# A change to a kernel

A Trainium2 kernel in raw Bass. Each change is traced through the code before it is run; then its result is given, and at the end why.

## The inputs

The reference program's inputs, by name, type and shape:

~~~text
x: float32 [1, 256, 256]
ctx_1024: float32 [1, 4096, 256]
mask_Bx1xS2_bk0: bool [1, 1, 4096]
mask_Bx1xSxS2_bf1: bool [1, 1, 256, 4096]
L0_xattn_W_out: float32 [256, 256]
L0_xattn_scale: float32 []
L0_xattn_log_C: float32 []
L0_attn_w_qkv: float32 [768, 256]
L0_attn_b_qkv: float32 [768]
L0_attn_qn_w: float32 [16]
L0_attn_kn_w: float32 [16]
L0_attn_w_proj: float32 [256, 256]
L0_attn_b_proj: float32 [256]
L0_ffn_weight: float32 [256, 256]
L1_xattn_Wq: float32 [256, 256]
L1_xattn_bq: float32 [256]
L1_xattn_Wk: float32 [256, 256]
L1_xattn_bk: float32 [256]
L1_xattn_Wv: float32 [256, 256]
L1_xattn_bv: float32 [256]
L1_xattn_Wo: float32 [256, 256]
L1_xattn_bo: float32 [256]
L1_attn_Wq: float32 [16, 64, 256]
L1_attn_bq: float32 [16, 64]
L1_attn_Wk: float32 [16, 64, 256]
L1_attn_bk: float32 [16, 64]
L1_attn_Wv: float32 [16, 64, 256]
L1_attn_bv: float32 [16, 64]
L1_attn_proj: float32 [1024, 256]
L1_ffn_g1: float32 [256]
L1_ffn_g2: float32 [256]
L1_ffn_Wq: float32 [256, 256]
L1_ffn_Wkc: float32 [64, 256]
L1_ffn_Wvc: float32 [64, 256]
L1_ffn_Wo: float32 [256, 256]
L1_ffn_Wr: float32 [8, 256]
L1_ffn_expert_bias: float32 [8]
L1_ffn_sW1: float32 [256, 256]
L1_ffn_sW2: float32 [256, 256]
L1_ffn_sW3: float32 [256, 256]
L1_ffn_eW1: float32 [8, 256, 256]
L1_ffn_eW2: float32 [8, 256, 256]
L1_ffn_eW3: float32 [8, 256, 256]
~~~

## The kernel

This version passes the check below. Parts that the changes do not touch are left out, as marked.

~~~python
from contextlib import ExitStack
import numpy as np
import concourse.bass as bass
from concourse import mybir
F32 = mybir.dt.float32
BF16 = mybir.dt.bfloat16
I32 = mybir.dt.int32
U8 = mybir.dt.uint8
ALU = mybir.AluOpType
ACT = mybir.ActivationFunctionType
AX = mybir.AxisListType
P = 128
S = 256
D = 256
S2 = 4096
H = 16
DH = D // H
QT = S // P
KT = D // P
NCH = S2 // P
UNIT_CH = NCH // 2
UNIT_KEYS = UNIT_CH * P
GROUP_CH = 4
GROUPS = UNIT_CH // GROUP_CH
PARTS = 3
MAXROW = 96
LOROW = MAXROW + PARTS
STACK = LOROW + DH
STACK0 = MAXROW + DH
KSPLIT = 1024
# ... lines 31 to 33 left out
E_DH = 64
# ... lines 35 to 47 left out
    def sb(self, name, shape, dt=F32):
        t = self.ctx.enter_context(self.nc.sbuf_tensor("sb_" + name, shape, dt))
        return t
    def sem(self, name):
        if name not in self.sems:
            self.sems[name] = self.ctx.enter_context(self.nc.semaphore(name))
        return self.sems[name]
class Order:
    def __init__(self, eng, sem, count):
        self.eng, self.sem, self.count = eng, sem, count
# ... lines 58 to 62 left out
def allocate(k):
    nc = k.nc
    k.kd0 = nc.dram_tensor("k_parts_l0", [8, P // DH, PARTS, DH, KSPLIT], BF16, kind="Internal").ap()
    k.kd1 = nc.dram_tensor("k_parts_l1", [H, PARTS * DH, S2], BF16, kind="Internal").ap()
    k.qd = nc.dram_tensor("q_parts", [2, PARTS, D, S], BF16, kind="Internal").ap()
    k.ps = k.ctx.enter_context(nc.psum_tensor("ps", [P, 8, 512], F32))
    k.x = k.sb("x", [P, QT, D])
    k.ident = k.sb("ident", [P, P])
    k.ident_bf = k.sb("ident_bf", [P, P], BF16)
    k.quad_sum = k.sb("quad_sum", [P, 32])
# ... lines 73 to 83 left out
    k.o_nat = k.sb("o_nat", [P, QT, D])
# ... lines 85 to 87 left out
    k.q_p = k.sb("q_p", [P, PARTS, KT, S], BF16)
    k.q_all = k.sb("q_all", [P, H, S], BF16)
    k.q_st = k.sb("q_st", [P, 2, S], BF16)
    k.k_st = k.sb("k_st", [P, 4, UNIT_KEYS], BF16)
# ... lines 92 to 94 left out
    k.probs = k.sb("probs", [P, 2, UNIT_KEYS // P, S])
    k.acc_sb = k.sb("acc_sb", [P, 2, S])
    k.rec = k.sb("rec", [P, 2, QT])
# ... lines 98 to 107 left out
    k.w1_o = k.sb("w1_o", [P, KT, D])
    k.b1_qo = k.sb("b1_qo", [P, 2, D])
    k.any_keep = k.sb("any_keep", [P, QT])
# ... lines 111 to 117 stand in the diff
    k.q_m = k.sb("q_m", [P, 2, S], BF16)
# ... lines 119 to 124 stand in the diff
    at = [0]
    def carve(n):
        at[0] += n
        return k.early[:, at[0] - n:at[0]]
# ... lines 129 to 156 left out
    k.inv = k.sb("inv", [P, 2 * H])
# ... lines 158 to 163 left out
    k.a_q = k.sb("a_q", [P, QT, D], BF16)
    k.a_qT = k.sb("a_qT", [P, KT, S], BF16)
    flat = lambda t, dims: t.rearrange(f"p {dims} -> p ({dims})")
# ... lines 167 to 172 stand in the diff
    k.kT_self = pf[:, 6144:6656].rearrange("p (t n) -> p t n", t=KT)
    k.v_self = pf[:, 6656:7680].rearrange("p (t h n) -> p t h n", t=KT, h=H)
    qa = flat(k.q_all[:, :, :], "h q").bitcast(F32)
# ... lines 176 to 178 left out
    k.e_kT = k.k_st[:, :, :].rearrange("p s n -> p (s n)").bitcast(F32)[:, 0:E_T * S].rearrange("p (t q) -> p t q", q=S)
# ... lines 180 to 243 left out
def store_q_parts(k, sp, layer):
    split, stored = k.sem("q_split"), k.sem("q_stored")
    sp.wait_ge(split, 1)
    for p in range(PARTS):
        sp.dma_start(k.qd[layer, p].rearrange("(t r) q -> r t q", t=KT), k.q_p[:, p]).then_inc(stored, 16)
Q_LOADS = 2 * PARTS + 1
def load_q_stack(k, sp, layer):
    stored, loaded = k.sem("q_stored"), k.sem("q_loaded")
    sp.wait_ge(stored, 16 * PARTS)
    rows = [(r * DH, r // 2) for r in range(2 * PARTS)] + [(LOROW, 0)]
    for row, p in rows:
        sp.dma_start(k.q_all[row:row + DH, :, :],
                     k.qd[layer, p].rearrange("(h d) q -> d h q", d=DH)).then_inc(loaded, 16)
    assert len(rows) == Q_LOADS
def load_k_unit(k, sp, kd, h, half, slot, loaded):
    ks = slice(half * UNIT_KEYS, (half + 1) * UNIT_KEYS)
    for r in range(PARTS):
        sp.dma_start(k.k_st[2 * DH * r:2 * DH * (r + 1), slot, :], kd[h, 0:2 * DH, ks]).then_inc(loaded, 16)
    sp.dma_start(k.k_st[LOROW:STACK, slot, :], kd[h, 2 * DH:3 * DH, ks]).then_inc(loaded, 16)
K_LOADS = PARTS + 1
def load_early_weights(k, sp):
# ... lines 265 to 267 left out
    sp.dma_start(k.b_qkv0[:, :], i["L0_attn_b_qkv"].unsqueeze(0).to_broadcast([P, 3 * D])).then_inc(w2, 16)
    sp.dma_start(k.b_proj0[:, :], i["L0_attn_b_proj"].unsqueeze(0).to_broadcast([P, D])).then_inc(w2, 16)
    sp.dma_start(k.w_qkn[:, 0, :], i["L0_attn_qn_w"].unsqueeze(0).to_broadcast([P, DH])).then_inc(w2, 16)
    sp.dma_start(k.w_qkn[:, 1, :], i["L0_attn_kn_w"].unsqueeze(0).to_broadcast([P, DH])).then_inc(w2, 16)
# ... lines 272 to 274 left out
    sp.dma_start(k.b1_qo[:, 0, :], i["L1_xattn_bq"].unsqueeze(0).to_broadcast([P, D])).then_inc(w2, 16)
    sp.dma_start(k.b1_qo[:, 1, :], i["L1_xattn_bo"].unsqueeze(0).to_broadcast([P, D])).then_inc(w2, 16)
    sp.dma_start(k.w_proj0[:, :, :], i["L0_attn_w_projT"].rearrange("(t p) n -> p t n", p=P)).then_inc(w2, 16)
W2_LOADS = 12
def load_ctx_pair(k, eng, n, loaded):
    eng.dma_start(k.v_pairs[:, n], k.i["ctx_by_pair"][:, n]).then_inc(loaded, 16)
# ... lines 281 to 283 left out
def load_block(k, eng, n, blk):
    eng.dma_start(blk[:, n % 3], k.i["ctxT_blocks"][n]).then_inc(k.sem(f"ctxT_in{n % 3}"), 16)
# ... lines 286 to 298 left out
def load_k0_unit(k, sp, unit, slot, loaded):
    rows = unit.rearrange("b s d n -> (s d) b n")
    dst = k.k_st[:, slot, :].rearrange("p (b n) -> p b n", n=KSPLIT)
    for r in range(PARTS):
        sp.dma_start(dst[2 * DH * r:2 * DH * (r + 1)], rows[0:2 * DH]).then_inc(loaded, 16)
    sp.dma_start(dst[MAXROW:STACK0], rows[2 * DH:3 * DH]).then_inc(loaded, 16)
# ... lines 305 to 316 left out
def stage_cross0(k):
    nc, i = k.nc, k.i
    probs = k.probs[:, :, :, :]
# ... lines 320 to 323 left out
    k_in = [k.sem(f"a_k_in{j}") for j in range(4)]
# ... lines 325 to 328 left out
    blk = late[:, PARTS * KSPLIT:2 * PARTS * KSPLIT].rearrange("p (b n) -> p b n", n=KSPLIT)
    def scores_bank(g):
        return k.ps[:, 2 * (g % 2):2 * (g % 2) + 2, :].rearrange("p b (c q) -> p (b c) q", q=S)
    def turned(n):
        return k.ps[0:STACK0, 6 + n % 2, :].bitcast(BF16)
# ... lines 334 to 343 left out
    with nc.Block() as block:
        @block.sync
        def _(sp):
# ... lines 347 to 364 left out
            def body(it, more):
                for j in range(4):
                    if more:
                        sp.wait_ge(s["scores"], it * 16 + 4 * (j + 1))
# ... lines 369 to 522 left out
        def _(pe):
            t = nc.tensor
            def turn(n):
                if n == 0:
                    pe.wait_ge(s["q_rows"], 2)
                if n >= 2:
                    pe.wait_ge(s["q_stack"], n - 1)
                for h in range(4):
                    if 4 * n + h < 2:
                        continue
                    for q in range(QT):
                        last = t.transpose(turned(n)[:, (h * QT + q) * P:(h * QT + q + 1) * P],
                                           k.q_rows[:, q * (H - 2) + 4 * n + h - 2, :], k.ident_bf[:, :])
                last.then_inc(s["q_turned"], 1)
            def qk(it, j, g, first):
                u = 4 * it + j
                if first and j == 0:
                    if g == 0:
                        pe.wait_ge(s["q_first"], 1)
                    if g % 2 == 0:
                        pe.wait_ge(first_in[g // 2], 16 * FIRST_LOADS)
                elif g == 0:
                    pe.wait_ge(k_in[j], 16 * K_LOADS * (it if j == 0 else it + 1))
                    if j % 2 == 0 and not first:
                        pe.wait_ge(s["staged"], u - 2)
                if not (first and j == 0 and g < 2):
                    pe.wait_ge(s["tanh"], 4 * u + g - 1)
                out = scores_bank(g)
                for c in range(GROUP_CH):
                    n = GROUP_CH * g + c
                    last = t.matmul(out[:, c, :], k.k_st[0:STACK0, j, n * P:(n + 1) * P], k.q_st[0:STACK0, j // 2, :],
                                    start=True, stop=True)
                last.then_inc(s["scores"], 1)
            def pv(it, j, c, first):
                b = j // 2
                if c == 0:
                    pe.wait_ge(s["exp"], 4 * it + j + 1)
                    if first:
                        if j == 0:
                            pe.wait_ge(s["keep"], 3)
                        pe.wait_ge(s["v_first"], 1 + b)
                    elif j % 2 == 0:
                        pe.wait_ge(s["o_read"], 2 * it + b - 1)
                for m in range(4):
                    ch = 4 * c + m
                    last = t.matmul(k.ps[32 * m:32 * m + 32, 4 + b, 0:S], k.v_st[:, b, (j % 2) * UNIT_CH + ch, :],
                                    probs[:, j % 2, ch, :], start=(j % 2 == 0 and c == 0), stop=(j % 2 == 1 and c == 3))
                if c == 3:
                    last.then_inc(s["pv"], 1)
            def sel(h, b):
                pe.wait_ge(s["acc_copied"], h + 1)
                for q in range(QT):
                    last = t.matmul(k.ps[:, 4 + b, S + 32 * q:S + 32 * (q + 1)], k.acc_sb[:, b, q * P:(q + 1) * P],
                                    k.quad_sum[:, :], start=True, stop=True)
                last.then_inc(s["sel"], 1)
            def project(it, j, first, second=False):
# ... lines 579 to 598 left out
                else:
                    for m in range(2):
                        ch = 2 * (j - 2) + m
# ... lines 602 to 650 left out
        def _(dve):
            v = nc.vector
            def split_k(it, j, first):
                n = 4 * it + j
                base = 6 * it + 3 * j
                src = k.ps[:, 6 + j, :]
# ... lines 657 to 690 left out
            def copy_acc(h, b):
                dve.wait_ge(s["pv"], 2 * h + 2)
                v.tensor_copy(k.acc_sb[:, b, :], k.ps[:, 4 + b, 0:S]).then_inc(s["acc_copied"], 1)
            def normalise(h, b):
                o = k.ps[:, 4 + b, S:S + 32 * QT].rearrange("p (q n) -> p q n", q=QT)
                dve.wait_ge(s["sel"], h + 1)
                v.reciprocal(k.rec[:, b, :], o[:, :, DH]).then_inc(s["rec"], 1)
                dve.wait_ge(s["rec"], h + 1)
                v.tensor_tensor(k.o_nat[:, :, bass.ds(h * DH, DH)], o[:, :, 0:DH],
                                k.rec[:, b, :].unsqueeze(2).to_broadcast([P, QT, DH]), ALU.mult).then_inc(s["o_read"], 1)
# ... lines 701 to 713 left out
            def turned_to_stack(n):
                h0 = 2 if n == 0 else 4 * n
                dve.wait_ge(s["q_turned"], n + 2)
                v.tensor_copy(k.q_all[0:STACK0, h0:4 * n + 4, :].rearrange("p h q -> p (h q)"),
                              turned(n)[:, (h0 - 4 * n) * S:4 * S]).then_inc(s["q_stack"], 1)
# ... lines 719 to 721 left out
            v.tensor_tensor(blk[:, 0], blk[:, 0], parts[:, 0, 0], ALU.subtract).then_inc(s["first_res"], 1)
# ... lines 723 to 727 left out
            v.tensor_tensor(parts[:, 0, 2], blk[:, 0], parts[:, 0, 1], ALU.subtract).then_inc(k.sem("k0_split"), 1)
# ... lines 729 to 772 left out
def keep_busy(k, n, bank, cols=2 * D):
    for _ in range(n):
        k.nc.tensor.matmul(k.ps[:, bank, 0:cols], k.ones_sq[:, :], k.w1_o[:, :, :].rearrange("p t n -> p (t n)")[:, 0:cols], start=True, stop=True)
def update_pe(k, pe, tag, src, n_k, w, turn, norm=True):
    if turn:
        transpose_rows(k, k.o_nat, 0, k.sem(tag + "_oT_ps"))
        keep_busy(k, 1, 3, D)
    pe.wait_ge(k.sem(tag + "_oT"), 1)
    rows_linear(k, src, n_k, w, None, 1, k.sem(tag + "_y"))
# ... lines 782 to 785 left out
def update_dve(k, dve, link, tag, bias, turn, norm=True):
# ... lines 787 to 800 left out
    def __init__(self, k, pairs, causal, q_of, k_of, v_of, out_of, scores, turned, interleave=1, joined=False):
# ... lines 802 to 804 left out
        self.scores, self.turned = scores, turned
# ... lines 806 to 812 left out
def small_pe(k, pe, a, ahead_of_values=None):
    t = k.nc.tensor
    s = {n: k.sem("small_" + n) for n in ("S", "exp", "pn", "PT", "PT_copied", "out")}
    def scores(n):
        heads, q = a.pairs[n]
        nk = a.tiles(q) * P
        if n >= 2:
            pe.wait_ge(s["exp"], 2 * (a.base + n - 1))
# ... lines 821 to 827 left out
    def turn(n):
        q = a.pairs[n][1]
        pe.wait_ge(s["pn"], 2 * (a.base + n + 1))
        if n >= 2:
            pe.wait_ge(s["PT_copied"], a.base + n - 1)
        for e in range(2):
            for c in range(a.tiles(q)):
                last = t.transpose(a.turned(n)[:, (2 * e + c) * P:(2 * e + c + 1) * P],
                                   k.sp_rows[:, n % 2, e, c * P:(c + 1) * P], k.ident[:, :])
        last.then_inc(s["PT"], 1)
# ... lines 838 to 859 left out
def small_act(k, act, a):
    sc = k.nc.scalar
    s = {n: k.sem("small_" + n) for n in ("max", "exp", "PT", "PT_copied", "out")}
    def copy_turned(n):
# ... lines 864 to 868 left out
        sc.activation(k.sp_T[:, n % 2, :].rearrange("p (e m) -> p e m", e=2)[:, :, 0:nk],
                      a.turned(n).rearrange("p (e m) -> p e m", e=2)[:, :, 0:nk], ACT.Copy).then_inc(s["PT_copied"], 1)
    for n, (_, q) in enumerate(a.pairs):
# ... lines 872 to 875 left out
        for e in range(2):
            sc.activation(k.sp_rows[:, n % 2, e, 0:nk], a.scores(n)[:, e, 0:nk], ACT.Exp,
                          bias=k.nmax[:, 2 * n + e:2 * n + e + 1],
                          accum_out=k.sums[:, 2 * n + e:2 * n + e + 1]).then_inc(s["exp"], 1)
# ... lines 880 to 882 left out
def small_dve(k, dve, a, beside=None):
    v = k.nc.vector
    s = {n: k.sem("small_" + n) for n in ("S", "max", "exp", "pn", "inv")}
    def row_max(n):
# ... lines 887 to 889 left out
        v.tensor_reduce(k.nmax[:, 2 * n:2 * n + 2], a.scores(n)[:, :, 0:nk], AX.X, ALU.max, negate=True).then_inc(s["max"], 1)
    row_max(0)
    row_max(1)
    for n, (_, q) in enumerate(a.pairs):
        nk = a.tiles(q) * P
        dve.wait_ge(s["exp"], 2 * (a.base + n + 1))
        v.reciprocal(k.inv[:, 2 * n:2 * n + 2], k.sums[:, 2 * n:2 * n + 2]).then_inc(s["inv"], 1)
        dve.wait_ge(s["inv"], a.base + n + 1)
        for e in range(2):
            v.tensor_scalar(k.sp_rows[:, n % 2, e, 0:nk], k.sp_rows[:, n % 2, e, 0:nk],
                            k.inv[:, 2 * n + e:2 * n + e + 1], None, ALU.mult).then_inc(s["pn"], 1)
# ... lines 901 to 904 left out
def stage_self0(k):
    nc = k.nc
    vec, sc, t = nc.vector, nc.scalar, nc.tensor
    quad = lambda h: slice(32 * (h // 2 % 4), 32 * (h // 2 % 4) + 32)
    half = lambda h: slice(64 * (h // 4 % 2), 64 * (h // 4 % 2) + 64)
    att = Small(k, [((h, h + 4), q) for h0 in (0, 2, 8, 10) for q in range(QT) for h in (h0, h0 + 1)], False,
                q_of=lambda h, q: k.q_four[half(h), h % 4, h // 8, q * P:(q + 1) * P],
                k_of=lambda h, nk: k.kT_self[half(h), h // 8, 0:nk],
                v_of=lambda h, c: k.v_self[:, c, h, :],
                out_of=lambda h, q, r: k.ps[quad(h), 4, h // 8 * S + q * P:h // 8 * S + (q + 1) * P],
                scores=lambda n: k.ps[:, 2 * (n % 2):2 * (n % 2) + 2, 0:S],
                turned=lambda n: k.ps[:, 6 + n % 2, :], joined=True)
    with nc.Block() as block:
        @block.sync
# ... lines 919 to 926 stand in the diff
        @block.gpsimd
        def _(pool):
# ... lines 929 to 931 left out
            for q in range(QT):
                pool.wait_ge(k.sem("b_qk_rows"), q + 1)
                heads = lambda a: a[:, q, :].rearrange("p (s h d) -> p s h d", s=2, d=DH)
                nc.gpsimd.tensor_tensor(heads(k.qk_w), heads(k.qk), k.w_qkn[:, :, :].unsqueeze(2).to_broadcast([P, 2, H, DH]),
# ... lines 936 to 974 left out
        def _(act):
# ... lines 976 to 980 left out
            for q in range(QT):
                act.wait_ge(k.sem("b_qk_rows"), q + 1)
                sc.activation(k.qk_sq[:, q, :], k.qk[:, q, :], ACT.Square).then_inc(k.sem("b_sq"), 1)
            mask_rows(1)
            act.wait_ge(k.sem("b_qkT"), 1)
            for e in range(2):
                sc.activation(k.q_four[:, e].rearrange("p c q -> p (c q)"), k.ps[:, 0, :], ACT.Copy, scale=k.four_mask[:, e:e + 1]).then_inc(k.sem("b_qkT_in"), 1)
            small_act(k, act, att)
        @block.vector
        def _(dve):
# ... lines 991 to 1005 left out
            for q in range(QT):
                dve.wait_ge(k.sem("b_qk"), q + 1)
                vec.tensor_tensor(k.qk[:, q, :], k.ps[:, 3 + q, :], k.b_qkv0[:, 0:2 * D], ALU.add).then_inc(k.sem("b_qk_rows"), 1)
# ... lines 1009 to 1019 left out
            vec.tensor_reduce(k.masked_f[:, :], k.mask_sum[:, :], AX.X, ALU.add).then_inc(k.sem("d_masked_sum"), 1)
            dve.wait_ge(k.sem("b_v"), 1)
            dve.wait_ge(k.sem("b_v_z"), 1)
            for e in range(2):
                of_par = lambda a: a.rearrange("p (j e d) -> p j e d", e=2, d=DH)[:, :, e, :]
                vec.tensor_tensor(k.v_self.rearrange("p t (j e) n -> p t j (e n)", e=2)[:, :, :, 48 * e:48 * e + DH],
                                  k.ps[:, 5, :].rearrange("p (t j e d) -> p t j e d", t=QT, e=2, d=DH)[:, :, :, e, :],
                                  of_par(k.b_qkv0[:, 2 * D:3 * D]).unsqueeze(1).to_broadcast([P, QT, H // 2, DH]), ALU.add).then_inc(k.sem("b_v_in"), 1)
# ... lines 1028 to 1038 left out
def split_rows1(vec, link, src, dst, done):
    n = dst.shape[1]
    pair = lambda m: dst[:, :, 2 * m * DH:2 * (m + 1) * DH].rearrange("p h (r c) -> p h r c", r=2)
    one = lambda m: dst[:, :, 2 * m * DH:2 * m * DH + DH]
    twice = src.unsqueeze(2).to_broadcast([P, n, 2, DH])
    link(vec.tensor_copy(pair(0), twice))
    link(vec.tensor_tensor(src, src, one(0), ALU.subtract))
    link(vec.tensor_copy(pair(1), twice))
    link(vec.tensor_tensor(src, src, one(1), ALU.subtract))
    link(vec.tensor_copy(dst[:, :, LOROW:STACK], one(0)))
# ... lines 1049 to 1078 stand in the diff
        body(0, True, False)
# ... lines 1080 to 1109 stand in the diff
            link = Order(pool, k.sem("pool_order"), k.pool_ordered).link
            link(g.memset(k.v_st[:, :, :, :], 0.0))
# ... lines 1112 to 1118 stand in the diff
            def m_parts(h, b):
                ops = 3 * h
                neg, res, out = k.m_neg[:, b], k.m_res[:, b], k.m_parts[:, b]
# ... lines 1122 to 1128 left out
                g.tensor_tensor(out[:, :, 2], res, out[:, :, 1], ALU.subtract).then_inc(s["m_parts"], 1)
# ... lines 1130 to 1133 left out
            m_parts(0, 0)
            m_parts(1, 1)
            pool.wait_ge(s["q_stack"], H // 4)
            with pool.Fori(1, H // 2) as it:
                stage(2 * it, 0, False)
                m_parts(2 * it, 0)
                stage(2 * it + 1, 1, False)
                m_parts(2 * it + 1, 1)
        @block.scalar
# ... lines 1143 to 1149 stand in the diff
                sc.activation(k.q_all[0:STACK, h0:4 * n + 4, :].rearrange("p h q -> p (h q)"), turned(n)[:, (h0 - 4 * n) * S:4 * S], ACT.Copy
# ... lines 1151 to 1176 stand in the diff
        @block.tensor
        def _(pe):
            t = nc.tensor
# ... lines 1180 to 1186 stand in the diff
                pe.wait_ge(s["copies"], 1)
                for h in range(4):
                    if 4 * n + h < 2:
                        continue
                    for q in range(QT):
                        last = t.transpose(turned(n)[:, (h * QT + q) * P:(h * QT + q + 1) * P],
                                           k.q_rows1[:, FIRST_ROWS + q * (H - 2) + 4 * n + h - 2, :], k.ident_bf[:, :])
                last.then_inc(s["q_turned"], 1)
# ... lines 1195 to 1251 stand in the diff
                        pe.wait_ge(s["acc_copied"], h)
                for m in range(GROUP_CH):
# ... lines 1254 to 1267 stand in the diff
                pe.wait_ge(k.sem("c_aq"), 1)
                o = k.ps[:, 2, :].bitcast(BF16)
                for q in range(QT):
                    for c in range(KT):
                        last = t.transpose(o[:, c * S + q * P:c * S + (q + 1) * P], k.a_q[:, q, c * P:(c + 1) * P], k.ident_bf[:, :])
# ... lines 1273 to 1280 left out
                keep_busy(k, 2, 6)
                pe.wait_ge(s["rows"], 1)
# ... lines 1283 to 1291 stand in the diff
                m_turn(0, 0, True)
                def body(it, first, last):
# ... lines 1294 to 1343 stand in the diff
                all_heads(True)
            with pe.Else():
                all_heads(False)
        @block.vector
        def _(dve):
            v = nc.vector
            link = Order(dve, k.sem("dve_order"), k.dve_ordered).link
# ... lines 1351 to 1367 stand in the diff
            dve.wait_ge(k.sem("c_xn0"), QT)
            link(v.tensor_reduce(k.a_scale[:, :], k.xn[:, :, :], AX.X, ALU.max, apply_absolute_value=True))
            link(v.tensor_scalar(k.a_scale[:, :], k.a_scale[:, :], 1e-8, None, ALU.add))
            link(v.reciprocal(k.a_inv[:, :], k.a_scale[:, :]))
# ... lines 1372 to 1395 left out
            for idx in range(n_m):
                m_read(0, 0, idx)
            m_all(0, 0)
            for idx in range(M_AHEAD):
# ... lines 1400 to 1416 stand in the diff
    for n, name in enumerate(("Wq", "Wk", "Wv")):
        sp.dma_start(k.e_w[:, n], i[f"L1_attn_{name}T"].rearrange("(t p) n -> p t n", p=P)).then_inc(done, 16)
# ... lines 1419 to 1421 left out
    sp.dma_start(k.e_bv, i["L1_attn_bv_row"].to_broadcast([P, 2 * E_T * E_DH])).then_inc(done, 16)
# ... lines 1423 to 1425 left out
    for half in range(2):
# ... lines 1427 to 1432 left out
    sp.dma_start(k.f_be, i["L1_ffn_expert_bias"].unsqueeze(0).to_broadcast([P, N_EXP])).then_inc(done, 16)
def rms_norm(k, dve, link, src, done):
# ... lines 1435 to 1440 left out
    for t in range(QT):
        v.tensor_scalar(k.xn[:, t, :], src[:, t, :], k.rs_y[:, t:t + 1], None, ALU.mult).then_inc(done, 1)
# ... lines 1443 to 1447 left out
def stage_self1(k):
    nc, i = k.nc, k.i
    v, sc, t = nc.vector, nc.scalar, nc.tensor
    by_two = lambda heads: [((h, h + 1), q) for h in range(0, heads, 2) for q in range(QT)]
    half = lambda h: slice(E_DH * (h % 2), E_DH * (h % 2) + E_DH)
    two_banks = lambda n: k.ps[:, 2 * (n % 2):2 * (n % 2) + 2, 0:S]
    turned = lambda n: k.ps[:, 6 + n % 2, :]
    causal = Small(k, by_two(2 * E_T), True,
# ... lines 1456 to 1459 left out
                   scores=two_banks, turned=turned, interleave=2)
    latent = Small(k, by_two(F_H), False,
# ... lines 1462 to 1465 left out
                   scores=two_banks, turned=turned)
# ... lines 1467 to 1478 left out
    with nc.Block() as block:
# ... lines 1480 to 1595 left out
        def _(act):
# ... lines 1597 to 1606 left out
            sc.activation(k.e_kT[:, 0, :], k.ps[:, 5, 0:S], ACT.Copy).then_inc(k.sem("f_qkv"), 1)
            act.wait_ge(k.sem("f_proj"), 3)
            sc.activation(k.f_v, k.ps[:, 6, 0:2 * E_DH].rearrange("p (t n) -> p t n", t=KT), ACT.Copy).then_inc(k.sem("f_qkv"), 1)
            small_act(k, act, latent)
            def gate(n):
# ... lines 1612 to 1614 left out
                sc.activation(k.f_tanh[:, n % 2, :], k.ps[:, n % 2, :], ACT.Tanh, scale=0.5).then_inc(k.sem("g_tanh"), 1)
# ... lines 1616 to 1623 left out
        def _(dve):
# ... lines 1625 to 1638 left out
            def copy_out(bank):
                dve.wait_ge(k.sem("small_out"), causal.base + 4 * (bank + 1))
                v.tensor_copy(k.e_oT.rearrange("p (b g) i c -> p b (g i c)", b=4)[:, bank, :], k.ps[:, 4 + bank % 2, :]).then_inc(k.sem("e_oT"), 1)
# ... lines 1642 to 1778 left out
~~~

## The check

Each version is built for the chip and then run in the instruction-level simulator with its race detector on. The run must end, and the outputs must be finite and agree with the reference within bounds. A version can fail by a data race, a semaphore race, a deadlock, NaN or inf, wrong values, a read of memory that it has not written, or a refusal by the build. The simulator fills memory that was never written with NaN and refuses most reads of bytes that still belong to an earlier tile.

## Change 1, to the kernel above

~~~diff
--- before.py
+++ after.py
@@ -111,7 +111,7 @@
     k.mask_sum = k.sb("mask_sum", [P, QT])
     k.masked_f = k.sb("masked_f", [P, 1])
     k.masked_i = k.sb("masked_i", [1, 1], I32)
-    k.m_blk = k.sb("m_blk", [P, 2, QT, S2 // 512])
+    k.m_blk = k.sb("m_blk", [P, 2, QT, S2 // 1024])
     k.m_neg = k.sb("m_neg", [P, 2, QT])
     k.m_res = k.sb("m_res", [P, 2, QT])
     k.m_parts = k.sb("m_parts", [P, 2, QT, PARTS], BF16)
@@ -119,6 +119,7 @@
     vf = k.v_rows[:, :, :].rearrange("p c d -> p (c d)")
     k.mask_bias = vf[:, 0:4096].bitcast(BF16).rearrange("p (t n) -> p t n", t=QT)
     k.q_rows1 = vf[:, 4096:6144].bitcast(BF16)[:, 0:QT * H * STACK].rearrange("p (h c) -> p h c", c=STACK)
+    k.k_m = vf[:, 4096:6144].bitcast(BF16).rearrange("p (b n) -> p b n", b=2)
     k.mask_u8 = vf[:, 4096:6144].bitcast(U8).rearrange("p (t n) -> p t n", t=QT)
     k.early = k.sb("early", [P, 8192])
     k.bias_rows = k.sb("bias_rows", [P, 4 * D])
@@ -167,6 +168,7 @@
     pf = flat(k.probs[:, :, :, :], "b c q")
     k.qk_w = pf[:, 0:1024].rearrange("p (t n) -> p t n", t=QT)
     k.q_four = pf[:, 1024:3072].rearrange("p (e c q) -> p e c q", e=4, c=KT)
+    k.o_raw = flat(k.q_p[:, :, :, :], "s t q").bitcast(F32)[:, 0:QT * H * (DH + 1)].rearrange("p (t h c) -> p t h c", t=QT, h=H)
     k.ones_bf = k.q_p.rearrange("p s t q -> p (s t q)")[MAXROW:LOROW, 0:1024]
     k.qk = pf[:, 4096:5120].rearrange("p (t n) -> p t n", t=QT)
     k.qk_sq = pf[:, 5120:6144].rearrange("p (t n) -> p t n", t=QT)
@@ -919,8 +921,8 @@
         def _(sp):
             sp.dma_start(k.mask_u8, k.i["mask_Bx1xSxS2_bf1"].rearrange("a b (t p) n -> p (a b t) n", p=P)).then_inc(k.sem("d_mask_in"), 16)
             for h in range(2):
-                for quarter in range(4):
-                    load_k1_quarter(k, sp, h, h, quarter, k.sem(f"d_k_in{h}{quarter}"))
+                for piece in range(3):
+                    load_k1_piece(k, sp, h, h, piece, k.sem(f"d_k_in{h}{piece}"))
             sp.dma_start(k.k_st[MAXROW:LOROW, :, :].rearrange("p s (a b) -> p (s a) b", b=1024),
                          k.ones_bf.unsqueeze(1).to_broadcast([PARTS, 8, 1024])).then_inc(k.sem("w2_in"), 16)
             sp.wait_ge(k.sem("w2_in"), 16 * (W2_LOADS + 1))
@@ -1049,30 +1051,34 @@
     vec.tensor_copy(pair(2), twice).then_inc(done, 1)
 K_LOADS1 = PARTS + 1
 QUARTER = S2 // 4
-def load_k1_quarter(k, sp, h, b, quarter, loaded):
-    src = k.kd1[h, :, quarter * QUARTER:(quarter + 1) * QUARTER]
-    dst = k.k_st[:, 2 * b + quarter // 2, quarter % 2 * QUARTER:(quarter % 2 + 1) * QUARTER]
+PIECES1 = ((0, QUARTER), (QUARTER, QUARTER), (UNIT_KEYS, UNIT_KEYS))
+def load_k1_piece(k, sp, h, b, piece, loaded):
+    key0, n = PIECES1[piece]
+    src = k.kd1[h, :, key0:key0 + n]
+    dst = k.k_st[:, 2 * b + key0 // UNIT_KEYS, key0 % UNIT_KEYS:key0 % UNIT_KEYS + n]
     for r in range(PARTS):
         sp.dma_start(dst[2 * DH * r:2 * DH * (r + 1), :], src[0:2 * DH, :]).then_inc(loaded, 16)
     sp.dma_start(dst[LOROW:STACK, :], src[2 * DH:3 * DH, :]).then_inc(loaded, 16)
 def stage_cross1(k):
     nc = k.nc
     groups = 2 * GROUPS
-    m_blocks = S2 // 512
-    n_m = QT * m_blocks
-    M_AHEAD = 4
-    ACC_BANK, M_BANK, M_BANKS = 4, 5, 3
-    SEL_TURN = n_m - M_AHEAD
+    units = 2 * groups
+    n_m = QT * S2 // 1024
+    M_AHEAD = 2
+    ACC_BANK, M_BANK, FIRST_BANK = 3, 4, 4
+    SCORE_BANKS = (0, 1, 2) * 5 + (0,)
+    TURN_BANK = 1
+    HALF_ROWS = 64
     FIRST_ROWS = 2 * QT
     q_rest = k.xn.rearrange("p t d -> p (t d)")[:, 0:QT * (H - 2) * DH].rearrange("p (h d) -> p h d", d=DH)
     probs = k.probs[:, :, :, :].rearrange("p b (g c) q -> p (b g) c q", c=GROUP_CH)
     s = {n: k.sem("d_" + n) for n in (
         "scores", "exp", "pv", "q_staged", "v_staged", "m_scores", "m_read", "m_neg", "m_ops", "m_parts",
         "m_turned", "m_rows", "acc_copied", "sel", "rec", "o_read", "rows", "copies", "q_turned", "q_first", "q_stack")}
-    k_in = [[k.sem(f"d_k_in{b}{n}") for n in range(4)] for b in range(2)]
+    k_in = [[k.sem(f"d_k_in{b}{n}") for n in range(3)] for b in range(2)]
     qm_in = [k.sem(f"d_qm_in{b}") for b in range(2)]
-    def scores_bank(g):
-        return k.ps[:, 2 * (g % 2):2 * (g % 2) + 2, :].rearrange("p b (c q) -> p (b c) q", q=S)
+    def scores_bank(u):
+        return k.ps[:, SCORE_BANKS[u], :].rearrange("p (c q) -> p c q", q=S)
     def turned(n):
         return k.ps[0:STACK, n, :].bitcast(BF16)
     def pairs_of_heads(eng, body):
@@ -1080,30 +1086,35 @@
         with eng.Fori(1, H // 2 - 1) as it:
             body(it, False, False)
         body(H // 2 - 1, False, True)
-    def m_bank(turn):
-        return M_BANK + turn % M_BANKS
-    def m_turn_of(idx):
-        return idx - M_AHEAD if idx >= M_AHEAD else SEL_TURN + 1 + idx
-    def m_beside(it, b, n0, n1, last):
-        if n1 <= n_m - M_AHEAD:
-            exists, head, idx0 = not (last and b == 1), ((it, 1) if b == 0 else (it + 1, 0)), M_AHEAD
+    sums_of_parts = k.ps[:, ACC_BANK, S:S + 32 * QT].rearrange("p (q n) -> p q n", q=QT)
+    def m_banks(idx):
+        return slice(M_BANK + 2 * (idx % 2), M_BANK + 2 * (idx % 2) + 2)
+    def m_beside(it, b, n, last):
+        if n < n_m - M_AHEAD:
+            exists, head, idx = not (last and b == 1), ((it, 1) if b == 0 else (it + 1, 0)), M_AHEAD + n
         else:
-            exists, head, idx0 = not last, (it + 1, b), M_AHEAD - n_m
-        return [(head[0], head[1], idx0 + n) for n in range(n0, n1)] if exists else []
+            exists, head, idx = not last, (it + 1, b), M_AHEAD + n - n_m
+        return (head[0], head[1], idx) if exists else None
     with nc.Block() as block:
         @block.sync
         def _(sp):
             def load_q(h, b):
-                sp.dma_start(k.q_m[0:MAXROW, b, :], k.q_all[0:MAXROW, h, :]).then_inc(qm_in[b], 16)
+                for row in (0, HALF_ROWS):
+                    sp.dma_start(k.q_m[row:row + HALF_ROWS, b, :], k.q_all[0:HALF_ROWS, h, :]).then_inc(qm_in[b], 16)
+            def load_k_m(h, b):
+                for row in (HALF_ROWS, HALF_ROWS + 2 * DH):
+                    sp.dma_start(k.k_m[row:row + 2 * DH, b, :], k.kd1[h, 0:2 * DH, UNIT_KEYS:S2]).then_inc(qm_in[b], 16)
             load_late_weights(k, sp)
             sp.wait_ge(s["q_stack"], H // 4)
             with sp.Fori(1, H // 2) as it:
                 for b in range(2):
                     sp.wait_ge(s["m_read"], n_m * 2 * it + n_m * (b - 1))
                     load_q(2 * it + b, b)
-                    for quarter in range(4):
-                        sp.wait_ge(s["scores"], 16 * it - 16 + 8 * b + 2 * (quarter + 1))
-                        load_k1_quarter(k, sp, 2 * it + b, b, quarter, k_in[b][quarter])
+                    for piece in range(3):
+                        sp.wait_ge(s["scores"], 2 * units * it - 2 * units + units * b + (4, 8, 16)[piece])
+                        load_k1_piece(k, sp, 2 * it + b, b, piece, k_in[b][piece])
+                        if piece == 0:
+                            load_k_m(2 * it + b, b)
         @block.gpsimd
         def _(pool):
             g = nc.gpsimd
@@ -1112,7 +1123,7 @@
             link(g.memset(k.v_st[:, :, :, DH], 1.0))
             def stage(h, b, fresh):
                 if not fresh:
-                    pool.wait_ge(s["scores"], groups * h - groups)
+                    pool.wait_ge(s["scores"], units * h - units)
                     g.tensor_copy(k.q_st[0:STACK, b, :], k.q_all[0:STACK, h, :]).then_inc(s["q_staged"], 1)
                     pool.wait_ge(s["pv"], groups * h - groups)
                 g.tensor_copy(k.v_st[:, b, :, 0:DH], k.v_proj[:, :, bass.ds(h * DH, DH)]).then_inc(s["v_staged"], 1)
@@ -1143,7 +1154,7 @@
         def _(act):
             sc = nc.scalar
             act.wait_ge(s["q_turned"], 1)
-            sc.activation(k.q_st[0:STACK, :, :].rearrange("p b q -> p (b q)"), turned(ACC_BANK)[:, 0:2 * S], ACT.Copy).then_inc(s["q_first"], 1)
+            sc.activation(k.q_st[0:STACK, :, :].rearrange("p b q -> p (b q)"), turned(FIRST_BANK)[:, 0:2 * S], ACT.Copy).then_inc(s["q_first"], 1)
             for n in range(H // 4):
                 h0 = 2 if n == 0 else 4 * n
                 act.wait_ge(s["q_turned"], n + 2)
@@ -1151,26 +1162,31 @@
                               ).then_inc(s["q_stack"], 1)
             def body(it, first, last):
                 for b in range(2):
-                    for g in range(groups):
-                        n = 16 * it + 8 * b + g
-                        act.wait_ge(s["scores"], n + 1)
-                        if not (first and b == 0):
-                            act.wait_ge(s["pv"], n - groups + 1)
-                        sc.activation(probs[:, g], scores_bank(g), ACT.Exp).then_inc(s["exp"], 1)
-                        if g == 0 and not (first and b == 0):
-                            copy_acc(2 * it + b - 1, 1 - b)
+                    h = 2 * it + b
+                    if not (first and b == 0):
+                        copy_acc(h - 1, 1 - b)
+                    for u in range(units):
+                        act.wait_ge(s["scores"], units * h + u + 1)
+                        if u % 2 == 0 and not (first and b == 0):
+                            act.wait_ge(s["pv"], groups * h - groups + u // 2 + 1)
+                        sc.activation(probs[:, u // 2, 2 * (u % 2):2 * (u % 2) + 2, :], scores_bank(u), ACT.Exp).then_inc(s["exp"], 1)
+                        if u == 6 and not (first and b == 0):
+                            copy_out(h - 1)
                     if not (last and b == 1):
-                        m_rows(2 * it + b + 1, 1 - b, first and b == 0)
+                        m_rows(h + 1, 1 - b, first and b == 0)
             def m_rows(h, b, fresh=False):
                 act.wait_ge(s["m_turned"], h + 1)
                 if fresh:
                     act.wait_ge(s["q_first"], 1)
                 else:
                     act.wait_ge(s["q_staged"], h - 1)
-                sc.activation(k.q_st[MAXROW:LOROW, b, :], k.ps[MAXROW:LOROW, 0, 0:S], ACT.Copy).then_inc(s["m_rows"], 1)
+                sc.activation(k.q_st[MAXROW:LOROW, b, :], k.ps[MAXROW:LOROW, TURN_BANK, 0:S], ACT.Copy).then_inc(s["m_rows"], 1)
             def copy_acc(h, b):
                 act.wait_ge(s["pv"], groups * h + groups)
                 sc.activation(k.acc_sb[:, b, :], k.ps[:, ACC_BANK, 0:S], ACT.Copy).then_inc(s["acc_copied"], 1)
+            def copy_out(h):
+                act.wait_ge(s["sel"], h + 1)
+                sc.activation(k.o_raw[:, :, bass.ds(h, 1), :], sums_of_parts[:, :, 0:DH + 1].unsqueeze(2), ACT.Copy).then_inc(s["o_read"], 1)
             m_rows(0, 0, True)
             pairs_of_heads(act, body)
             copy_acc(H - 1, 1)
@@ -1180,7 +1196,7 @@
             def turn_first():
                 for h in range(2):
                     for q in range(QT):
-                        last = t.transpose(turned(ACC_BANK)[:, (h * QT + q) * P:(h * QT + q + 1) * P],
+                        last = t.transpose(turned(FIRST_BANK)[:, (h * QT + q) * P:(h * QT + q + 1) * P],
                                            k.q_rows1[:, q * 2 + h, :], k.ident_bf[:, :])
                 last.then_inc(s["q_turned"], 1)
             def turn(n):
@@ -1195,57 +1211,60 @@
             def m_scores(it, b, idx, masked, first, begin=False):
                 h = 2 * it + b
                 blk, q = divmod(idx, QT)
-                quarter = idx // 4
+                fresh = first and h < 2
                 if idx == 0 and begin:
                     pe.wait_ge(s["q_first"], 1)
+                    pe.wait_ge(k_in[b][2], 16 * K_LOADS1)
                 elif idx == 0:
-                    pe.wait_ge(qm_in[b], 16 * it)
+                    pe.wait_ge(qm_in[b], 64 * it)
                 if idx % 4 == 0:
-                    pe.wait_ge(k_in[b][quarter], 16 * K_LOADS1 * (it + 1))
-                bank_before = {0: -2, 1: -1, 2: -3, 3: 0, 4: 2, 5: 3, 6: 1}.get(idx, idx - M_BANKS)
-                if idx == 2 and not begin and not (first and b == 0):
-                    pe.wait_ge(s["o_read"], h - 2)
-                elif not (begin and b == 0 and idx < 3):
-                    pe.wait_ge(s["m_read"], n_m * h + bank_before + 1)
-                o = k.ps[:, m_bank(m_turn_of(idx)), :]
-                key0 = (blk % (m_blocks // 2)) * 512
-                qs = k.q_st if first and h < 2 else k.q_m
-                last = t.matmul(o, qs[0:MAXROW, b, q * P:(q + 1) * P],
-                                k.k_st[0:MAXROW, 2 * b + blk // (m_blocks // 2), key0:key0 + 512], start=True, stop=not masked)
+                    pe.wait_ge(k_in[b][idx // 4], 16 * K_LOADS1 * (it + 1))
+                if not (begin and b == 0 and idx < 2):
+                    pe.wait_ge(s["m_read"], n_m * h + idx - 1)
+                out = k.ps[:, m_banks(idx), :]
+                key, qs = slice(blk * 512, (blk + 1) * 512), slice(q * P, (q + 1) * P)
+                if fresh:
+                    for half in range(2):
+                        last = t.matmul(out[:, half, :], k.q_st[0:MAXROW, b, qs], k.k_st[0:MAXROW, 2 * b + half, key],
+                                        start=True, stop=not masked)
+                else:
+                    t.matmul(out[:, 0, :], k.q_m[0:HALF_ROWS, b, qs], k.k_st[0:HALF_ROWS, 2 * b, key], start=True, stop=not masked)
+                    last = t.matmul(out[:, 1, :], k.q_m[HALF_ROWS:P, b, qs], k.k_m[HALF_ROWS:P, b, key], start=True, stop=not masked)
                 if masked:
-                    last = t.matmul(o, k.ident_bf[:, :], k.mask_bias[:, q, blk * 512:(blk + 1) * 512], start=False, stop=True)
+                    for half in range(2):
+                        key0 = half * UNIT_KEYS + blk * 512
+                        last = t.matmul(out[:, half, :], k.ident_bf[:, :], k.mask_bias[:, q, key0:key0 + 512], start=False, stop=True)
                 last.then_inc(s["m_scores"], 1)
             def m_turn(it, b, begin=False):
                 h = 2 * it + b
                 pe.wait_ge(s["m_parts"], h + 1)
                 if not begin:
-                    pe.wait_ge(s["exp"], groups * h - 1)
+                    pe.wait_ge(s["exp"], units * h - 2)
                 for q in range(QT):
-                    last = t.matmul(k.ps[MAXROW:LOROW, 0, q * P:(q + 1) * P], k.m_parts[:, b, q, :], k.ident_bf[:, :],
+                    last = t.matmul(k.ps[MAXROW:LOROW, TURN_BANK, q * P:(q + 1) * P], k.m_parts[:, b, q, :], k.ident_bf[:, :],
                                     start=True, stop=True)
                 last.then_inc(s["m_turned"], 1)
-            def qk(it, b, g, masked, first):
-                h, j = 2 * it + b, 2 * b + g // GROUPS
-                n = groups * h + g
-                if g == 0:
+            def qk(it, b, u, masked, first):
+                h, j = 2 * it + b, 2 * b + u // groups
+                if u == 0:
                     pe.wait_ge(s["m_rows"], h + 1)
-                if g % 2 == 0:
-                    pe.wait_ge(k_in[b][g // 2], 16 * K_LOADS1 * (it + 1))
-                if not (first and b == 0 and g < 2):
-                    pe.wait_ge(s["exp"], n - 1)
-                out = scores_bank(g)
-                for c in range(GROUP_CH):
-                    ch = GROUP_CH * (g % GROUPS) + c
+                if u in (0, 4, 8):
+                    pe.wait_ge(k_in[b][u // 4], 16 * K_LOADS1 * (it + 1))
+                if not (first and b == 0 and u < 3) and u != 1:
+                    pe.wait_ge(s["exp"], units * h + (u - 2 if u != 2 else -1) if u != 0 else units * h)
+                out = scores_bank(u)
+                for c in range(2):
+                    ch = 2 * (u % groups) + c
                     last = t.matmul(out[:, c, :], k.k_st[0:STACK, j, ch * P:(ch + 1) * P], k.q_st[0:STACK, b, :],
                                     start=True, stop=not masked)
                     if masked:
-                        ch = GROUP_CH * g + c
+                        ch = 2 * u + c
                         for q in range(QT):
                             last = t.matmul(out[:, c, q * P:(q + 1) * P], k.mask_bias[:, q, ch * P:(ch + 1) * P],
                                             k.ident_bf[:, :], start=False, stop=(q == QT - 1))
                 last.then_inc(s["scores"], 1)
             def pv(h, b, g, first):
-                pe.wait_ge(s["exp"], groups * h + g + 1)
+                pe.wait_ge(s["exp"], units * h + 2 * g + 2)
                 if g == 0:
                     pe.wait_ge(s["v_staged"], h + 1)
                     if not first:
@@ -1254,14 +1273,12 @@
                     last = t.matmul(k.ps[32 * m:32 * m + 32, ACC_BANK, 0:S], k.v_st[:, b, GROUP_CH * g + m, :], probs[:, g, m, :],
                                     start=(g == 0), stop=(g == groups - 1))
                 last.then_inc(s["pv"], 1)
-            def sel(h, b, m_read, o_read):
+            def sel(h, b, fresh):
                 pe.wait_ge(s["acc_copied"], h + 1)
-                pe.wait_ge(s["m_read"], m_read)
-                if o_read is not None:
-                    pe.wait_ge(s["o_read"], o_read)
+                if not fresh:
+                    pe.wait_ge(s["o_read"], h)
                 for q in range(QT):
-                    last = t.matmul(k.ps[:, m_bank(SEL_TURN), 32 * q:32 * (q + 1)], k.acc_sb[:, b, q * P:(q + 1) * P],
-                                    k.quad_sum[:, :], start=True, stop=True)
+                    last = t.matmul(sums_of_parts[:, q, :], k.acc_sb[:, b, q * P:(q + 1) * P], k.quad_sum[:, :], start=True, stop=True)
                 last.then_inc(s["sel"], 1)
             def all_heads(masked):
                 keep_busy(k, 4, 6, D)
@@ -1283,9 +1300,9 @@
                 turn_first()
                 for idx in range(n_m):
                     m_scores(0, 0, idx, masked, True, True)
-                    if idx in (10, 13):
-                        turn(2 * (idx // 3) - 6)
-                        turn(2 * (idx // 3) - 5)
+                    if idx in (4, 6):
+                        turn(idx - 4)
+                        turn(idx - 3)
                 for idx in range(M_AHEAD):
                     m_scores(0, 1, idx, masked, True, True)
                 pe.wait_ge(s["q_stack"], H // 4)
@@ -1294,50 +1311,53 @@
                     for b in range(2):
                         h = 2 * it + b
                         behind = not (first and b == 0)
-                        before = behind and not (first and b == 1)
-                        def m_some(n0, n1):
-                            for x in m_beside(it, b, n0, n1, last):
-                                m_scores(*x, masked, first)
+                        def m_next(n):
+                            at = m_beside(it, b, n, last)
+                            if at:
+                                m_scores(*at, masked, first)
+                        m_next(0)
+                        m_next(1)
                         if behind:
-                            pv(h - 1, 1 - b, groups - 2, not before)
-                            pv(h - 1, 1 - b, groups - 1, not before)
-                        m_some(0, 1)
+                            pv(h - 1, 1 - b, groups - 2, False)
+                        if behind:
+                            pv(h - 1, 1 - b, groups - 1, False)
                         qk(it, b, 0, masked, first)
-                        m_some(1, 4)
                         qk(it, b, 1, masked, first)
-                        m_some(4, 5)
                         qk(it, b, 2, masked, first)
-                        m_some(5, 6)
+                        m_next(2)
+                        if behind:
+                            sel(h - 1, 1 - b, first and b == 1)
+                        m_next(3)
+                        qk(it, b, 3, masked, first)
+                        qk(it, b, 4, masked, first)
+                        qk(it, b, 5, masked, first)
                         pv(h, b, 0, not behind)
                         pv(h, b, 1, not behind)
-                        m_some(6, 7)
-                        qk(it, b, 3, masked, first)
-                        m_some(7, 10)
-                        qk(it, b, 4, masked, first)
-                        m_some(10, 11)
-                        qk(it, b, 5, masked, first)
-                        m_some(11, 12)
+                        qk(it, b, 6, masked, first)
+                        m_next(4)
+                        m_next(5)
+                        qk(it, b, 7, masked, first)
+                        qk(it, b, 8, masked, first)
+                        qk(it, b, 9, masked, first)
                         pv(h, b, 2, not behind)
                         pv(h, b, 3, not behind)
-                        if behind:
-                            if last and b == 1:
-                                sel(h - 1, 1 - b, n_m * H, H - 2)
-                            else:
-                                sel(h - 1, 1 - b, n_m * (h + 1) + n_m - 2, None)
-                        m_some(12, 13)
-                        qk(it, b, 6, masked, first)
-                        m_some(13, 14)
-                        qk(it, b, 7, masked, first)
-                        m_some(14, 16)
+                        qk(it, b, 10, masked, first)
+                        qk(it, b, 11, masked, first)
+                        m_next(6)
+                        m_next(7)
+                        qk(it, b, 12, masked, first)
+                        qk(it, b, 13, masked, first)
                         pv(h, b, 4, not behind)
                         pv(h, b, 5, not behind)
+                        qk(it, b, 14, masked, first)
+                        qk(it, b, 15, masked, first)
                         if not (last and b == 1):
                             m_turn(*((it, 1) if b == 0 else (it + 1, 0)))
                 pairs_of_heads(pe, body)
                 for g in range(groups - 2, groups):
                     pv(H - 1, 1, g, False)
                 keep_busy(k, 1, 2, D)
-                sel(H - 1, 1, n_m * H, H - 1)
+                sel(H - 1, 1, False)
                 keep_busy(k, 1, 2, D)
             masked = pe.value_load(k.masked_i[0:1, 0:1], min_val=0, max_val=1)
             with pe.If(masked):
@@ -1351,17 +1371,25 @@
             def m_read(h, b, idx):
                 blk, q = divmod(idx, QT)
                 dve.wait_ge(s["m_scores"], n_m * h + idx + 1)
-                v.tensor_reduce(k.m_blk[:, b, q, blk:blk + 1], k.ps[:, m_bank(m_turn_of(idx)), :], AX.X, ALU.max).then_inc(s["m_read"], 1)
+                v.tensor_reduce(k.m_blk[:, b, q, blk:blk + 1], k.ps[:, m_banks(idx), :].rearrange("p b n -> p (b n)"), AX.X, ALU.max
+                                ).then_inc(s["m_read"], 1)
             def m_all(h, b):
                 dve.wait_ge(s["m_read"], n_m * h + n_m)
                 v.tensor_reduce(k.m_neg[:, b], k.m_blk[:, b], AX.X, ALU.max, negate=True).then_inc(s["m_neg"], 1)
-            def normalise(h, b):
-                o = k.ps[:, m_bank(SEL_TURN), 0:32 * QT].rearrange("p (q n) -> p q n", q=QT)
-                dve.wait_ge(s["sel"], h + 1)
-                v.reciprocal(k.rec[:, b, :], o[:, :, DH]).then_inc(s["rec"], 1)
-                dve.wait_ge(s["rec"], h + 1)
-                v.tensor_tensor(k.o_nat[:, :, bass.ds(h * DH, DH)], o[:, :, 0:DH],
-                                k.rec[:, b, :].unsqueeze(2).to_broadcast([P, QT, DH]), ALU.mult).then_inc(s["o_read"], 1)
+            def normalise():
+                inv = k.inv[:, :].rearrange("p (t h) -> p t h", t=QT)
+                dve.wait_ge(s["o_read"], H - 1)
+                v.reciprocal(inv[:, :, 0:H - 1], k.o_raw[:, :, 0:H - 1, DH]).then_inc(s["rec"], 1)
+                dve.wait_ge(s["rec"], 1)
+                for q in range(QT):
+                    v.tensor_tensor(k.o_nat[:, q, 0:(H - 1) * DH].rearrange("p (h d) -> p h d", d=DH), k.o_raw[:, q, 0:H - 1, 0:DH],
+                                    inv[:, q, 0:H - 1].unsqueeze(2).to_broadcast([P, H - 1, DH]), ALU.mult)
+            def normalise_last():
+                dve.wait_ge(s["sel"], H)
+                v.reciprocal(k.rec[:, 1, :], sums_of_parts[:, :, DH]).then_inc(s["rec"], 1)
+                dve.wait_ge(s["rec"], 2)
+                v.tensor_tensor(k.o_nat[:, :, (H - 1) * DH:D], sums_of_parts[:, :, 0:DH],
+                                k.rec[:, 1, :].unsqueeze(2).to_broadcast([P, QT, DH]), ALU.mult)
             dve.wait_ge(k.sem("b_y"), 1)
             link(v.tensor_tensor(k.x[:, :, :].rearrange("p t d -> p (t d)"), k.x[:, :, :].rearrange("p t d -> p (t d)"), k.ps[:, 1, :], ALU.add))
             layer_norm(k, dve, link, k.x, k.xn, k.sem("c_xn0"))
@@ -1400,17 +1428,15 @@
                 m_read(1, 1, idx)
             def body(it, first, last):
                 for b in range(2):
-                    h = 2 * it + b
-                    for mit, mb, idx in m_beside(it, b, 0, SEL_TURN, last):
-                        m_read(2 * mit + mb, mb, idx)
-                        if idx == n_m - 1:
-                            m_all(2 * mit + mb, mb)
-                    if not (first and b == 0):
-                        normalise(h - 1, 1 - b)
-                    for mit, mb, idx in m_beside(it, b, SEL_TURN, n_m, last):
-                        m_read(2 * mit + mb, mb, idx)
+                    for n in range(n_m):
+                        at = m_beside(it, b, n, last)
+                        if at:
+                            m_read(2 * at[0] + at[1], at[1], at[2])
+                            if at[2] == n_m - 1:
+                                m_all(2 * at[0] + at[1], at[1])
             pairs_of_heads(dve, body)
-            normalise(H - 1, 1)
+            normalise()
+            normalise_last()
 def load_late_weights(k, sp):
     i = k.i
     done = k.sem("e_w_in")
~~~

### Trace

1. Hunks in order.
- `m_blk`: last dim 8 → 4.
- New `k_m` on `vf[:, 4096:6144]`, bf16 [P, 2, 2048], the same bytes as `q_rows1` and `mask_u8`.
- New `o_raw` on `q_p` as fp32, 544 elements.
- `stage_self0`: 3 pieces per head, semaphores `d_k_in{h}{piece}`.
- `load_k1_piece`: 1024, 1024, 2048 keys. Constants: groups 8, units 16, n_m 8, M_AHEAD 2, ACC_BANK 3, m banks 4–5/6–7, score banks 0,1,2, TURN_BANK 1, FIRST_BANK 4.
- SP: `load_q` two DMAs, `load_k_m` two DMAs, all on `qm_in[b]`.
- Pool: `scores` wait in units.
- ACT: 16 exps per head, `copy_acc` first, `copy_out` at u = 6, `m_rows` from bank 1.
- PE: `turn_first`, `m_scores`, `m_turn`, `qk`, `pv`, `sel`, body order.
- DVE: two-bank reduce, `normalise` moved to the end.

2. Shapes. `o_raw` needs 2·16·17 = 544 of 3·2·256/2 = 768 words. `inv` is [P, 32] = QT·H. Piece 2 goes to slot 2b+1, columns 0:2048. `scores_bank(u)` is [P, 2, 256], one bank. `blk` runs 0..3, matching `m_blk`. All fit.

3. `qm_in[b]`. Four DMAs of 16 per trip give 64·it, the value of `pe.wait_ge(qm_in[b], 64 * it)`. The next trip's loads sit behind `m_read ≥ n_m·(h−1)`, which needs head h−2's `m_scores`, so no later increment meets an earlier wait. `k_in[b][piece]` rises 64 per head; reloads wait for `scores ≥ 16(h−2) + 4, 8, 16`, after the qk's that waited on the earlier value.

4. Aliasing of `k_m` over `q_rows1`. First write: it = 1, after `sp.wait_ge(s["q_stack"], H // 4)`. Each `q_stack` increment follows `q_turned ≥ n+2`, so all transposes reading `q_rows1` are done. Rewrites for head h follow `m_read ≥ 8(h−1)`, which covers head h−2's matmuls.

5. Score banks. Bank of u: 0,1,2,…,u=15 → 0. For u ≥ 3 the wait `exp ≥ 16h+u−2` means exp(u−3) is done, same bank. For u = 0, `exp ≥ 16h` covers exp(15) of h−1, bank 0, and everything earlier, so u = 1 needs no exp wait; u = 2 waits `16h−1`, exp(14), bank 2. `m_turn` for h writes bank 1 after `exp ≥ 16h−2`, exp(13), the last user of bank 1. `qk(…,1)` follows `m_rows ≥ h+1` at u = 0, so ACT's read of the turn is done.

6. Can the streams block each other? ACT at head h: `copy_acc(h−1)` waits `pv ≥ 8h`; PE issues pv(h−1, 6), (h−1, 7), needing `exp ≥ 16h`, done before. `m_rows(h)` ran at the end of head h−1 after `m_turn`, which needs `m_parts ≥ h+1`; idx 7 of head h was issued at `m_next(5)`. `sel(h−1)` needs `acc_copied ≥ h` and `o_read ≥ h−1`, from `copy_out(h−2)` a head earlier. exp waits `pv ≥ 8h−8+u//2+1 ≤ 8h`. SP for head h+2 waits `m_read ≥ 8(h+1)` (head h, done during h−1) and `scores ≥ 16h+4`; PE needs `qm_in` and `k_in[b][0]` at `m_next(6)` of head h, after qk 11. `k_in[b][1]` (scores 16h+8) is needed at idx 4. No cycle.

7. Bank 3 now holds the accumulator (columns 0:256) and `sums_of_parts` (256:320). The Trainium skill, "PSUM — Partial Sum Buffer", states that two engines on the same bank × quadrant at once collide even on disjoint columns, and that a `first_mm` clears the bank's bits. Accesses at head h ≥ 1:
- ACT `copy_acc(h−1)` reads 0:256 after `pv ≥ 8h`.
- PE `sel(h−1)` writes 256:320 after `acc_copied ≥ h`; issued before pv(h, 0), whose `start=True` reopens the group, so no open group loses its bits.
- PE pv(h, 0) writes 0:256 in all four quadrants, after `exp ≥ 16h+2`; pv(h, 1) after `16h+4`.
- ACT `copy_out(h−1)` reads 256:320, all partitions, after exp(6) and `sel ≥ h`.

8. Is `copy_out(h−1)` ordered with pv(h, 0) and pv(h, 1)? PE order: sel, m_next(3), qk3, qk4, qk5, pv0, pv1, qk6. ACT's exp(6) waits `scores ≥ 16h+7`, incremented by qk6's last matmul. That skill page states that MATMULs start and complete in program order, so pv0 and pv1 are complete. `copy_out` is queued behind that wait on ACT. This side closes.

9. Is it ordered with pv(h, 2), the next writer of bank 3? pv(h, 2) waits `exp ≥ 16h + 2·2 + 2 = 16h+6`, exp(5) only. It is issued after qk7, qk8, qk9; qk9 waits `exp ≥ 16h+7`, which is exp(6) complete. For h = 1: qk9 waits exp ≥ 23, pv2 waits exp ≥ 22. `copy_out` is issued after exp(6), so that increment says nothing about it. No `o_read` wait that covers `copy_out(h−1)` stands before pv2: the one in `sel(h−1)` asks only for `o_read ≥ h−1`, which is `copy_out(h−2)`, and the `g == 0` block does not apply for g = 2. pv(h, 3) waits `16h+8`, exp(7), which comes after `copy_out` on ACT, but pv2 precedes it. So after exp(6) completes, ACT reads bank 3 columns 256:320 while PE runs qk9 (two matmuls) and then writes bank 3 columns 0:256, with no semaphore between. The bytes are disjoint, the bank and quadrants are the same: a PSUM bank conflict, unordered at every head from 1 to 15.

10. Does the printed `stage_cross0` share this layout safely? There `normalise` reads bank 4+b columns S.., and pv of the next user waits `o_read ≥ 2·it+b−1` before writing. That wait keeps reader and writer apart; the new code has no counterpart.

11. m banks. idx waits `m_read ≥ 8h+idx−1`, the read of idx−2, same pair. Bank 4 first holds `turned(FIRST_BANK)`; idx 0 waits `q_first ≥ 1`. `turn(0..3)` uses banks 0–3; `q_stack ≥ 4` precedes the body. The two row-tile matmuls write different banks. Fresh path reads slot 2b+1 behind the new `k_in[b][2]` wait. With `first` and h = 2 (`m_next(6)` at b = 0) the `k_m` path is used, loaded at it = 1.

12. `k_st` slot 2b reload against `m_scores` reads: behind the `m_read` wait at the top of the trip. Rows: `q_m[0:64]` and `[64:128]` hold parts 0,0,1,1; `k_m` rows hold parts 0,1,0,1, as `k_st[0:64]`. The maximum omits the third q part, a small shift that cancels in the normalisation.

13. `o_raw` heads 0..14 are written by `copy_out`; `normalise` waits `o_read ≥ 15`. `normalise_last` reads bank 3 after `sel ≥ 16`; `sel(15)` waited `o_read ≥ 15`. The removed `o_read` increments on `o_nat` writes are replaced by nothing printed; the later reader's lines are left out. Whether the `ones_bf` DMA from `q_p` is done before `o_raw` is written rests on the `w2_in` wait in the earlier stage, which covers it.

14. Weighing. Counts agree, no deadlock was found, and values look right. The one open pair is `copy_out(h−1)` against pv(h, 2) in bank 3, first met at head 1; it is unordered on every schedule and close in time. A detector working by bytes alone would miss it, which leaves room for a pass. The forecast is a PSUM bank conflict.

Verdict before the run: it fails with a data race (chance of passing: 30 in 100).

### Result

The version failed with a data race.

~~~text
PsumBankConflict: PSUM bank conflict (core 0): PE WRITE(ps) and the earlier Activation READ(ps) both use PSUM bank 3, partitions 0-31, and nothing orders them: the earlier instruction is Activation instruction #262 and engine PE is only synchronized with Activation instructions through #261.
Prior Instruction I-2651 : ACT Activation wait:S[d_sel]>=1 out=[dt.float32@sb_q_p_set:[[768, 128], [272, 2], [1, 17]]] in=[dt.float32@ps_set+1792:[[4096, 128], [32, 2], [1, 17]], 0, 1, 0] func=ActivationFunctionType.Copy  update:S[d_o_read]++1
Current Instruction I-4760 :  PE Matmult wait:S[d_exp]>=22 out=[dt.float32@ps_set+1536:[[4096, 32], [1, 256]]] in=[dt.float32@sb_probs_set+2048:[[8192, 128], [1, 256]], dt.float32@sb_v_st_set+1280:[[2048, 128], [1, 32]]] start_tensor_calc=False stop_tensor_calc=False tile_size=(128, 32) tile_position=(0, 0) 
~~~

## Trying a fix

Step 9 found it: PE I-4760, waiting `d_exp`>=22, is `pv(1, 1, 2, False)` writing bank 3; Activation I-2651 (#262), waiting `d_sel`>=1, is `copy_out(0)`. PE covers Activation only through #261. `pv` at `g == 2` must wait for `o_read` >= h, after qk6 has released ACT.

~~~diff
--- before.py
+++ after.py
@@ -1270,4 +1270,6 @@
                     if not first:
                         pe.wait_ge(s["acc_copied"], h)
+                if g == 2 and not first:
+                    pe.wait_ge(s["o_read"], h)
                 for m in range(GROUP_CH):
                     last = t.matmul(k.ps[32 * m:32 * m + 32, ACC_BANK, 0:S], k.v_st[:, b, GROUP_CH * g + m, :], probs[:, g, m, :],
~~~

The h-th `o_read` increment is `copy_out(h-1)`, so the wait orders every later bank 3 write of head h behind it. Its `sel(h-1)` and qk6 are already issued, so no cycle forms; head 15 waits for 15, the full count. Head 0 is exempt. What remains is a later fault that the early stop hid, chiefly where `o_nat` and `normalise` meet left-out lines. Chance of passing: 84 in 100.

The patched version passed the check.

The run confirms that ordering the `pv` at `g == 2` behind `copy_out` is enough for the check; the patched version was not run on a chip. The patch cures the fault and keeps the two regions in bank 3. It gives up the overlap of that `pv` with `copy_out`, which the shared bank forbids anyway. The `o_read` wait in `sel` is now redundant but harmless. No other printed place needs mending.

## Why change 1 failed

The deciding rule is in the message and in the Trainium skill, "PSUM — Partial Sum Buffer": two engines on one bank × quadrant collide even on disjoint columns, with status 1004 and mostly wrong reads. Both agree, so a chip is exposed too (not run). Before the change the sums lay in `m_bank(SEL_TURN)`, outside `ACC_BANK`, and `o_read` waits guarded their reuse.

The trace in hindsight. Step 9 decided it, and the result shows its pair at head 1. Step 13 is loose at "The removed `o_read` increments on `o_nat` writes are replaced by nothing printed": `copy_out` now increments `o_read`, 15 times against 16, though no `o_nat` write does. Step 14's "values look right" rests on step 12, where the call of `split_rows1` and the writes of `kd1` are left out, and on the left-out later reader of `o_nat` in step 13; the pass of the patched version bears it out within the check's bounds. The first result settles step 14's doubt: for two engines in PSUM the detector works by bank and quadrant, not by bytes alone.

To carry over. When a change places a second PSUM region in a bank that matmuls keep accumulating into, take each ACT or DVE access of that region and check that the next matmul into the same bank × quadrant is ordered after it. A wait on that access's own increment does this, and so does a wait on an increment ordered after the access, as exp(7) is here for `pv` at `g == 3`. A wait on an instruction issued before the access does not.
